# A change to a kernel

A Trainium2 kernel in Tile for eight cores. Each change is traced through the code before it is run; then its result is given, and at the end why.

## The inputs

From the reference program:

~~~python
kernel_name = 'mk_seq_preln_d1_jaxref_r8_ee266e'
~~~

The reference program's inputs, by name, type and shape, before any split over the cores:

~~~text
L0_attn_x: bfloat16 [16, 256, 256]
L0_attn_w_q_down: bfloat16 [192, 256]
L0_attn_q_norm_w: bfloat16 [192]
L0_attn_w_q_nope: bfloat16 [2048, 192]
L0_attn_w_q_rope: bfloat16 [1024, 192]
L0_attn_w_kv_down: bfloat16 [64, 256]
L0_attn_kv_norm_w: bfloat16 [64]
L0_attn_w_k_nope: bfloat16 [2048, 64]
L0_attn_w_v_up: bfloat16 [2048, 64]
L0_attn_w_k_rope: bfloat16 [64, 256]
L0_attn_w_o: bfloat16 [256, 2048]
L0_ffn_up_kernel: bfloat16 [256, 1024]
L0_ffn_up_bias: bfloat16 [1024]
L0_ffn_down_kernel: bfloat16 [1024, 256]
L0_ffn_down_bias: bfloat16 [256]
~~~

## The kernel

This version passes the check below.

~~~python
from contextlib import ExitStack
import numpy as np
import ml_dtypes
import concourse.bass as bass
import concourse.tile as tile
from concourse import mybir
from concourse.kernels.custom_comms.mesh import tile_mesh_allgather_device
ALL = ("core_a", "core_b", "hbm")
GROUPS = [list(range(8))]
F32 = mybir.dt.float32
BF = mybir.dt.bfloat16
I32 = mybir.dt.int32
U16 = mybir.dt.uint16
AF = mybir.ActivationFunctionType
OP = mybir.AluOpType
AX = mybir.AxisListType
SHIFT = 55.0
SCALE = 192.0 ** -0.5
def input_shard_spec():
    return {
        "L0_attn_x": (ALL, None, None),
        "L0_attn_w_v_up": (ALL, None),
        "L0_attn_w_o": (None, ALL),
        "L0_ffn_up_kernel": (None, ALL),
        "L0_ffn_down_kernel": (ALL, None),
    }
def _tables():
    inv = 1.0 / 10000.0 ** (np.arange(0, 64, 2, dtype=np.float32) / 64.0)
    fr = np.arange(256, dtype=np.float32)[:, None] * inv[None, :]
    cos, sin = np.cos(fr), np.sin(fr)
    q = np.stack([np.tile(cos.T, (4, 1)), np.tile(sin.T, (4, 1))], axis=1)
    k = np.stack([cos.reshape(2, 128, 32), sin.reshape(2, 128, 32)], axis=0)
    k = k.transpose(2, 1, 0, 3)
    k = np.ascontiguousarray(k).astype(np.float32).reshape(128, 128)
    first = np.concatenate([np.eye(128).astype(ml_dtypes.bfloat16).view(np.float32), k], axis=1)
    return np.ascontiguousarray(first), q.astype(ml_dtypes.bfloat16)
def kernel(tc, ins, outs):
    nc = tc.nc
    out = outs[0]
    x = ins["L0_attn_x"]
    cst_np, qtab_np = _tables()
    cst_d = nc.inline_tensor(cst_np, name="cst")
    qtab_d = nc.inline_tensor(qtab_np, name="qtab")
    with (
        tc.sbuf_pool(name="const", bufs=1) as cp,
        tc.sbuf_pool(name="work", bufs=2) as wk,
        ExitStack() as stack,
    ):
        early = ExitStack()
        banks = [early.enter_context(tc.psum_pool(name=f"bank{i}", bufs=1)) for i in range(8)]
        def C(shape, dt, name):
            return cp.tile(shape, dt, name=name)
        def bank(i, shape, dt, name):
            return banks[i].tile(shape, dt, name=name, tag="p")
        def psm(shape, dt, name):
            return pools["m"].tile(shape, dt, name=name, tag="m")
        def pso(shape, dt, name):
            return pools["o"].tile(shape, dt, name=name, tag="o")
        pools = {}
        cst = C([128, 192], F32, "cst")
        ident = cst[:, 0:64].bitcast(BF)
        ktab = cst[:, 64:192].rearrange("p (t c d) -> p t c d", t=2, c=2)
        x_sb = C([128, 4, 256], BF, "x_sb")
        natq = C([96, 2, 256], BF, "natq")
        natk = C([128, 256], BF, "natk")
        wqp = C([128, 3104], BF, "wq")
        wq = wqp[:, 0:3072].rearrange("p (h e q) -> p h e q", h=8, e=2)
        wk_ = C([128, 8, 2, 64], BF, "wk_")
        wr = C([128, 8, 192], BF, "wr")
        qtab = C([128, 2, 256], BF, "qtab_sb")
        nw = C([128, 256], BF, "nw")
        upb = C([8, 128], BF, "upb")
        upw = C([128, 2, 128], BF, "upw")
        dnw = C([128, 256], BF, "dnw")
        wv = C([128, 2, 64], BF, "wv")
        wo = C([128, 2, 256], BF, "wo")
        dbias = C([128, 256], BF, "dbias")
        def row(name, n):
            return ins[name][:].rearrange("(a b) -> a b", a=1).broadcast_to([128, n])
        xr = x[:, :, :].rearrange("b (s p) h -> p (b s) h", p=128)
        nc.sync.dma_start(out=x_sb[:, 0:2, :], in_=xr[:, 0:2, :])
        nc.scalar.dma_start(out=cst[:], in_=cst_d[:, :])
        nc.sync.dma_start(out=natq[:], in_=ins["L0_attn_w_q_down"][:, :].rearrange("(a p) h -> p a h", p=96))
        nc.sync.dma_start(out=natk[0:64, :], in_=ins["L0_attn_w_kv_down"][:, :])
        nc.sync.dma_start(out=natk[64:128, :], in_=ins["L0_attn_w_k_rope"][:, :])
        nc.sync.dma_start(out=wr[:], in_=ins["L0_attn_w_q_rope"][:, :].rearrange("(r j) q -> r j q", j=8))
        nc.sync.dma_start(out=x_sb[:, 2:4, :], in_=xr[:, 2:4, :])
        nc.sync.dma_start(out=wq, in_=ins["L0_attn_w_q_nope"][:, :].rearrange("(h p e) q -> p h e q", p=128, e=2))
        nc.sync.dma_start(out=wk_[:], in_=ins["L0_attn_w_k_nope"][:, :].rearrange("(h p e) q -> p h e q", p=128, e=2))
        nc.gpsimd.dma_start(out=nw[:, 0:192], in_=row("L0_attn_q_norm_w", 192))
        nc.gpsimd.dma_start(out=nw[:, 192:256], in_=row("L0_attn_kv_norm_w", 64))
        nc.gpsimd.dma_start(out=dnw[:], in_=ins["L0_ffn_down_kernel"][:, :])
        nc.gpsimd.dma_start(out=upw[:], in_=ins["L0_ffn_up_kernel"][:, :].rearrange("(k p) f -> p k f", p=128))
        nc.sync.dma_start(out=qtab[:], in_=qtab_d[:, :, :])
        nc.sync.dma_start(out=wo[:], in_=ins["L0_attn_w_o"][:, :].rearrange("(k p) v -> p k v", p=128))
        nc.sync.dma_start(out=wv[:], in_=ins["L0_attn_w_v_up"][:, :].rearrange("(h v) l -> v h l", v=128))
        nc.sync.dma_start(out=upb[:], in_=ins["L0_ffn_up_bias"][:].rearrange("(a b) -> a b", a=8))
        nc.sync.dma_start(out=dbias[:], in_=row("L0_ffn_down_bias", 256))
        nshift = C([128, 1], F32, "nshift")
        eps5 = C([128, 1], F32, "eps5")
        eps6 = C([128, 1], F32, "eps6")
        nhalf = C([128, 4], F32, "nhalf")
        kt_tok = C([128, 4, 129], BF, "kt_tok")
        st = C([128, 4, 6], F32, "st")
        mv = C([128, 4, 2], F32, "mv")
        rs1 = C([128, 4], F32, "rs1")
        xn = C([128, 4, 256], BF, "xn")
        xnT = C([128, 2, 512], BF, "xnT")
        cqT = C([96, 2, 512], BF, "cqT")
        Kp = C([128, 512], BF, "Kp")
        ss = C([128, 4, 2], F32, "ss")
        rr = C([128, 4, 2], F32, "rr")
        wT = C([128, 2, 320], BF, "wT")
        junk = C([128, 256], BF, "junk")
        R = C([96, 2, 2, 16, 4, 8], BF, "R")
        M = C([96, 2, 1024], BF, "M")
        vcol = C([128, 8], F32, "vcol")
        pack = C([128, 768], BF, "pack")
        pall = C([128, 8, 768], BF, "pall")
        Qps, abs_, t1s, t3s = [], [], [], []
        for b in range(2):
            Qps.append(C([128, 4, 4, 256], BF, f"Qp{b}"))
            abs_.append(C([128, 2, 4, 256], BF, f"ab{b}"))
            t1s.append(C([128, 4, 256], BF, f"t1{b}"))
            t3s.append(C([128, 4, 256], BF, f"t3{b}"))
        def rsqrt_cols(dst, src, n, eps):
            nc.gpsimd.tensor_scalar(dst, src, eps, None, op0=OP.add)
            nc.gpsimd.tensor_tensor(dst, dst, nhalf[:, 0:n], op=OP.pow)
        def rsqrt_act(dst, src, n, eps):
            lt = wk.tile([128, n], F32, name="lt")
            nc.scalar.activation(lt[:], src, AF.Ln, bias=(eps5 if eps == 1e-5 else eps6)[:], scale=1.0)
            nc.scalar.activation(dst, lt[:], AF.Exp, scale=-0.5)
        def ln1_stats(b, parts=(0, 1)):
            for i in parts:
                t = 2 * b + i
                nc.vector.bn_stats(st[:, t, :], x_sb[:, t, :])
                nc.vector.bn_aggr(mv[:, t, :], st[:, t, :])
        def ln1_apply(b):
            rsqrt_act(rs1[:, 2 * b:2 * b + 2], mv[:, 2 * b:2 * b + 2, 1], 2, 1e-5)
            for t in (2 * b, 2 * b + 1):
                nc.vector.tensor_scalar(xn[:, t, :], x_sb[:, t, :], mv[:, t, 0:1], rs1[:, t:t + 1], op0=OP.subtract, op1=OP.mult)
        def down_weights():
            for kk in range(2):
                p = bank(1 + kk, [128, 320], BF, "wTp")
                cs = slice(kk * 128, kk * 128 + 128)
                for a in range(2):
                    nc.tensor.transpose(p[:, a * 96:a * 96 + 96], natq[:, a, cs], ident[0:96, 0:96])
                nc.tensor.transpose(p[:, 192:320], natk[:, cs], ident)
                nc.scalar.copy(wT[:, kk, :], p[:])
        def x_transposed(b):
            p = bank(4, [128, 2, 256], BF, "xnTp")
            for i in range(2):
                for kk in range(2):
                    nc.tensor.transpose(p[:, kk, i * 128:i * 128 + 128], xn[:, 2 * b + i, kk * 128:kk * 128 + 128], ident)
            nc.vector.tensor_copy(xnT[:, :, b * 256:b * 256 + 256], p[:])
        def proj_mm(b, bk):
            prs = [bank(bk[i], [128, 256], F32, "pr")[:] for i in range(2)]
            pk = bank(bk[2], [128, 2, 64], F32, "prk")
            for i in range(2):
                t = 2 * b + i
                for kk in range(2):
                    nc.tensor.matmul(prs[i], lhsT=xnT[:, kk, t * 128:t * 128 + 128], rhs=wT[:, kk, 0:256], start=(kk == 0), stop=(kk == 1))
            for i in range(2):
                t = 2 * b + i
                for kk in range(2):
                    nc.tensor.matmul(pk[:, i, :], lhsT=xnT[:, kk, t * 128:t * 128 + 128], rhs=wT[:, kk, 256:320], start=(kk == 0), stop=(kk == 1))
            return prs, pk
        def proj_norm(b, prs):
            for i in range(2):
                t = 2 * b + i
                nc.scalar.activation(junk[:, 0:192], prs[i][:, 0:192], AF.Square, scale=192.0 ** -0.5, accum_out=ss[:, t, 0:1])
                nc.scalar.activation(junk[:, 192:256], prs[i][:, 192:256], AF.Square, scale=0.125, accum_out=ss[:, t, 1:2])
            s2 = ss[:, 2 * b:2 * b + 2, :].rearrange("p t c -> p (t c)")
            r2 = rr[:, 2 * b:2 * b + 2, :].rearrange("p t c -> p (t c)")
            rsqrt_act(r2, s2, 4, 1e-6)
        def rope_k(b, pk):
            m1 = wk.tile([128, 2, 2, 32], F32, name="m1")
            m2 = wk.tile([128, 2, 2, 32], F32, name="m2")
            for i in range(2):
                prk = pk[:, i, :].rearrange("p (a d) -> p a d", a=2)
                cosb = ktab[:, i, 0:1, :].broadcast_to([128, 2, 32])
                sinb = ktab[:, i, 1:2, :].broadcast_to([128, 2, 32])
                nc.vector.tensor_tensor(m1[:, i], prk, cosb, op=OP.mult)
                nc.vector.tensor_tensor(m2[:, i], prk, sinb, op=OP.mult)
            kk_ = kt_tok[:, 2 * b:2 * b + 2, :]
            nc.gpsimd.tensor_tensor(kk_[:, :, 0:32], m1[:, :, 0, :], m2[:, :, 1, :], op=OP.subtract)
            nc.gpsimd.tensor_tensor(kk_[:, :, 32:64], m1[:, :, 1, :], m2[:, :, 0, :], op=OP.add)
        cqs = [C([128, 192], BF, f"cq{t}") for t in range(4)]
        def latents_q(b, prs):
            for i in range(2):
                nc.vector.scalar_tensor_tensor(cqs[2 * b + i][:], prs[i][:, 0:192], rr[:, 2 * b + i, 0:1], nw[:, 0:192], op0=OP.mult, op1=OP.mult)
        def latents_qT(b, p2):
            for i in range(2):
                for c in range(2):
                    nc.tensor.transpose(p2[:, c, i * 128:i * 128 + 128], cqs[2 * b + i][:, c * 96:c * 96 + 96], ident)
            nc.vector.tensor_copy(cqT[:, :, b * 256:b * 256 + 256], p2[:])
        def latents_kv(b, prs):
            for i in range(2):
                t = 2 * b + i
                nc.vector.scalar_tensor_tensor(kt_tok[:, t, 64:128], prs[i][:, 192:256], rr[:, t, 1:2], nw[:, 192:256], op0=OP.mult, op1=OP.mult)
        def keys(b, p3):
            for i in range(2):
                nc.tensor.transpose(p3[:, i * 128:i * 128 + 128], kt_tok[:, 2 * b + i, 0:128], ident)
            nc.scalar.copy(Kp[:, b * 256:b * 256 + 256], p3[:])
        def rope_weights_mm(c, bk):
            pb = bank(bk, [96, 8, 128], BF, "pb")
            for j in range(8):
                nc.tensor.transpose(pb[:, j, :], wr[:, j, c * 96:c * 96 + 96], ident)
            return pb
        def rope_weights_out(c, a, pb, copy):
            sv = pb[:].rearrange("p j (h a d) -> p a h d j", h=16, a=2)
            copy(R[:, c, a], sv[:, a])
        def absorbed_weights(c, bk):
            pa = [bank(i, [128, 512], F32, "pa") for i in bk]
            for J in range(8):
                for e in range(2):
                    for h2 in range(2):
                        ps = slice(64 * h2, 64 * h2 + 64)
                        o = J * 384 + e * 192 + c * 96
                        nc.tensor.matmul(pa[h2][:, J * 64:J * 64 + 64], lhsT=wqp[ps, o:o + 128], rhs=wk_[ps, J, e, :], start=(e == 0), stop=(e == 1))
            Mv = M[:, c, :].rearrange("p (j h l) -> p j h l", j=8, h=2)
            for h2 in range(2):
                nc.scalar.copy(Mv[:, :, h2, :], pa[h2][0:96, :].rearrange("p (j l) -> p j l", j=8))
        def rope_mm(b, g, dst):
            bs = slice(b * 256, b * 256 + 256)
            for a in range(2):
                for c in range(2):
                    l = R[:, c, a, 4 * g:4 * g + 4].rearrange("p h d j -> p (h d j)")
                    nc.tensor.matmul(dst[:, a, :], lhsT=l, rhs=cqT[:, c, bs], start=(c == 0), stop=(c == 1))
            return dst
        def rope_out(b, g, dst):
            nc.scalar.copy(abs_[b][:, :, g, :], dst)
        def rope_rot(b, g2, eng=None):
            gs = slice(2 * g2, 2 * g2 + 2)
            A, B = abs_[b][:, 0, gs, :], abs_[b][:, 1, gs, :]
            t1, t3 = t1s[b], t3s[b]
            cosb = qtab[:, 0:1, :].broadcast_to([128, 2, 256])
            sinb = qtab[:, 1:2, :].broadcast_to([128, 2, 256])
            t2 = wk.tile([128, 2, 256], BF, name="t2")
            t4 = wk.tile([128, 2, 256], BF, name="t4")
            Q = Qps[b]
            first = b == 0 and g2 == 0
            eng = eng or nc.vector
            def place(a, e, ta, tb, op):
                for h4 in range(4):
                    ps = slice(32 * h4, 32 * h4 + 32)
                    dst = Q[32 * a:32 * a + 32, h4, gs, :]
                    if first:
                        (nc.gpsimd if h4 == 3 else nc.vector).tensor_tensor(dst, ta[ps, gs], tb[ps], op=op)
                    else:
                        if h4 == 0:
                            e.tensor_tensor(ta[:, gs], ta[:, gs], tb[:], op=op)
                        (nc.gpsimd if h4 % 2 else nc.sync).dma_start(out=dst, in_=ta[ps, gs])
            nc.vector.tensor_tensor(t1[:, gs], A, cosb, op=OP.mult)
            nc.vector.tensor_tensor(t2[:], B, sinb, op=OP.mult)
            if first:
                place(0, nc.vector, t1, t2, OP.subtract)
            eng.tensor_tensor(t3[:, gs], B, cosb, op=OP.mult)
            eng.tensor_tensor(t4[:], A, sinb, op=OP.mult)
            if not first:
                place(0, nc.vector, t1, t2, OP.subtract)
            place(1, eng, t3, t4, OP.add)
        def latent_mm(b, jj, dst):
            bs = slice(b * 256, b * 256 + 256)
            for j in range(2):
                J = jj * 2 + j
                for c in range(2):
                    nc.tensor.matmul(dst[:, j, :], lhsT=M[:, c, J * 128:J * 128 + 128], rhs=cqT[:, c, bs], start=(c == 0), stop=(c == 1))
            return dst
        def latent_out(b, jj, dst, copy):
            Q2 = Qps[b][:, :, jj, :].rearrange("p (j e) q -> p e j q", e=2)
            for e in range(2):
                copy(Q2[64:128, e], dst[64 * e:64 * e + 64])
        wt_ = C([128, 16, 32], BF, "wt_")
        wa = C([128, 16, 32], BF, "wa")
        qa = C([128, 16, 32], BF, "qa")
        hi = C([128, 512], BF, "hi")
        lo = C([128, 512], BF, "lo")
        lo2 = C([128, 512], BF, "lo2")
        g4 = C([128, 16, 32], BF, "g4")
        g5 = C([128, 4, 128], BF, "g5")
        sclb = C([128, 16], BF, "sclb")
        iscb = C([128, 16], BF, "iscb")
        g5f = g5[:].rearrange("p a b -> p (a b)").bitcast(U16)
        wtf = wt_[:].rearrange("p a b -> p (a b)").bitcast(U16)
        def quant_a():
            pq = bank(1, [128, 4, 128], BF, "pq")
            for kk in range(2):
                nc.tensor.transpose(pq[:, 2 + kk, :], dnw[:, kk * 128:kk * 128 + 128], ident)
            for kk in range(2):
                nc.tensor.transpose(pq[:, kk, :], upw[:, kk, :], ident)
            nc.vector.tensor_copy(wt_[:].rearrange("p a b -> p (a b)"), pq[:].rearrange("p a b -> p (a b)"))
        def quant_b():
            nc.vector.tensor_scalar(wa[:].rearrange("p a b -> p (a b)").bitcast(U16), wtf, 0x7FFF, None, op0=OP.bitwise_and)
            amax = C([128, 16], F32, "amax")
            nc.vector.tensor_reduce(amax[:], wa[:], axis=AX.X, op=OP.max)
            nc.vector.tensor_scalar(amax[:], amax[:], 1e-30, None, op0=OP.max)
            p2e = C([128, 16], F32, "p2e")
            nc.vector.tensor_scalar(p2e[:].bitcast(I32), amax[:].bitcast(I32), 0x7F800000, None, op0=OP.bitwise_and)
            nc.vector.tensor_scalar(sclb[:], p2e[:], 0.25, None, op0=OP.mult)
            isc = C([128, 16], F32, "isc")
            nc.vector.reciprocal(isc[:], sclb[:])
            nc.vector.tensor_copy(iscb[:], isc[:])
            nc.gpsimd.tensor_tensor(qa[:], wa[:], iscb[:].unsqueeze(2).broadcast_to([128, 16, 32]), op=OP.mult)
        def quant_c():
            qf = qa[:].rearrange("p a b -> p (a b)")
            nc.vector.tensor_scalar(lo[:], qf, 0.25, 0.5, op0=OP.is_ge, op1=OP.mult)
            nc.vector.tensor_scalar(lo2[:], qf, 0.75, 0.5, op0=OP.is_ge, op1=OP.mult)
            nc.vector.tensor_scalar(hi[:], qf, 1.0, None, op0=OP.max)
            nc.vector.tensor_scalar(hi[:].bitcast(U16), hi[:].bitcast(U16), 0x20, None, op0=OP.add)
            nc.vector.tensor_scalar(hi[:].bitcast(U16), hi[:].bitcast(U16), 0xFFC0, None, op0=OP.bitwise_and)
            nc.vector.tensor_scalar(hi[:], hi[:], 6.0, -1.0, op0=OP.min, op1=OP.add)
            nc.vector.tensor_scalar(g5f, wtf, 0x8000, None, op0=OP.bitwise_and)
            nc.gpsimd.tensor_tensor(lo[:], lo[:], lo2[:], op=OP.add)
            nc.gpsimd.tensor_tensor(hi[:], hi[:], lo[:], op=OP.add)
            nc.gpsimd.tensor_tensor(g4[:], hi[:].rearrange("p (a b) -> p a b", a=16), sclb[:].unsqueeze(2).broadcast_to([128, 16, 32]), op=OP.mult)
        def quant_d(pz):
            nc.vector.tensor_tensor(g5f, g5f, g4[:].rearrange("p a b -> p (a b)").bitcast(U16), op=OP.bitwise_or)
            for kk in range(4):
                nc.tensor.transpose(pz[:, kk, :], g5[:, kk, :], ident)
            nc.vector.tensor_copy(pack[:, 0:512], pz[:].rearrange("p a b -> p (a b)"))
        woT = C([128, 2, 256], BF, "woT")
        def value_weights_a(pw):
            for h in range(2):
                for kk in range(2):
                    nc.tensor.transpose(pw[:, h, kk * 128:kk * 128 + 128], wo[:, kk, h * 128:h * 128 + 128], ident)
            nc.vector.tensor_copy(woT[:], pw[:])
        def value_weights_b(pn):
            nc.tensor.matmul(pn[0:64, :], lhsT=wv[:, 0, :], rhs=woT[:, 0, :], start=True, stop=True)
            nc.tensor.matmul(pn[64:128, :], lhsT=wv[:, 1, :], rhs=woT[:, 1, :], start=True, stop=True)
            nc.scalar.copy(pack[:, 512:768], pn[:])
        def up_bias(vps):
            nc.tensor.transpose(vps[:], upb[:], ident[0:8, 0:8])
            nc.vector.tensor_copy(vcol[:], vps[:])
        warm = C([128, 512], BF, "warm")
        def keep_warm(n):
            pwm = bank(7, [128, 512], F32, "pwm")
            for _ in range(n):
                nc.tensor.matmul(pwm[:], lhsT=warm[:, 0:128], rhs=warm[:], start=True, stop=True)
        ET = mybir.EngineType
        stack.enter_context(tc.manual_schedule(engines={ET.PE, ET.Activation, ET.DVE, ET.Pool}))
        nc.scalar.preload_act_table_set("natural_log_exp_and_others")
        nc.vector.memset(warm[:], 0.0)
        nc.vector.memset(eps5[:], 1e-5)
        nc.vector.memset(eps6[:], 1e-6)
        nc.vector.memset(nshift[:], -SHIFT)
        nc.vector.memset(wqp[:, 3072:3104], 0.0)
        nc.gpsimd.memset(nhalf[:], -0.5)
        nc.gpsimd.memset(kt_tok[:, :, 128:129], 1.0)
        V = nc.vector.tensor_copy
        A = nc.scalar.copy
        HB = [128, 2, 256]
        keep_warm(5)
        ln1_stats(0)
        ln1_apply(0)
        down_weights()
        keep_warm(1)
        x_transposed(0)
        ln1_stats(1, (0,))
        pb0 = rope_weights_mm(0, 5)
        prs0, pk0 = proj_mm(0, (6, 3, 0))
        for a in range(2):
            rope_weights_out(0, a, pb0, V)
        ln1_stats(1, (1,))
        quant_a()
        pb1 = rope_weights_mm(1, 2)
        proj_norm(0, prs0)
        for a in range(2):
            rope_weights_out(1, a, pb1, A)
        keep_warm(2)
        latents_q(0, prs0)
        latents_qT(0, bank(4, [96, 2, 256], BF, "p2"))
        latents_kv(0, prs0)
        rope_k(0, pk0)
        ln1_apply(1)
        r0 = rope_mm(0, 0, bank(5, HB, F32, "pr2")[:])
        r1 = rope_mm(0, 1, bank(7, HB, F32, "pr2")[:])
        rope_out(0, 0, r0)
        rope_out(0, 1, r1)
        absorbed_weights(0, (1, 2))
        x_transposed(1)
        rope_rot(0, 0)
        absorbed_weights(1, (6, 3))
        keys(0, bank(0, [128, 256], BF, "p3"))
        r2 = rope_mm(0, 2, bank(5, HB, F32, "pr2")[:])
        r3 = rope_mm(0, 3, bank(7, HB, F32, "pr2")[:])
        rope_out(0, 2, r2)
        rope_out(0, 3, r3)
        l0 = latent_mm(0, 0, bank(1, HB, F32, "pl")[:])
        l1 = latent_mm(0, 1, bank(2, HB, F32, "pl")[:])
        latent_out(0, 0, l0, A)
        latent_out(0, 1, l1, A)
        prs1, pk1 = proj_mm(1, (4, 5, 3))
        proj_norm(1, prs1)
        rope_rot(0, 1)
        latents_q(1, prs1)
        latents_kv(1, prs1)
        rope_k(1, pk1)
        early.close()
        ps_s = stack.enter_context(tc.psum_pool(name="ps_s", bufs=2, reuse_waits="tile"))
        pools["o"] = stack.enter_context(tc.psum_pool(name="ps_o", bufs=1, reuse_waits="tile"))
        pools["m"] = stack.enter_context(tc.psum_pool(name="ps_m", bufs=2, reuse_waits="tile"))
        rl = C([128, 2, 4, 2, 4], F32, "rl")
        x2 = C([128, 4, 256], F32, "x2")
        xn2 = C([128, 4, 256], BF, "xn2")
        xn2T = C([128, 2, 512], BF, "xn2T")
        y = C([128, 4, 256], BF, "y")
        OT0 = C([128, 8, 256], BF, "OT0")
        OT1 = C([128, 8, 256], BF, "OT1")
        OTs = (OT0, OT1)
        Ps = {}
        Ons = {}
        def S(k, kt):
            b, g2, hp = k // 4, k % 4 // 2, k % 2
            if kt == 0:
                Ps[k] = wk.tile([128, 2, 2, 2, 256], BF, name="P", bufs=3)
            sc = ps_s.tile([128, 2, 512], F32, name="sc", tag="s")
            for i in range(2):
                nc.tensor.matmul(
                    sc[:, i, :], lhsT=Kp[:, b * 256 + kt * 128:b * 256 + kt * 128 + 128],
                    rhs=Qps[b][:, 2 * hp + i, 2 * g2:2 * g2 + 2, :].rearrange("p g q -> p (g q)"),
                    start=True, stop=True,
                )
            nc.scalar.activation(Ps[k][:, kt].rearrange("p h g q -> p (h g q)"), sc[:].rearrange("p h q -> p (h q)"), AF.Exp, bias=nshift[:], scale=SCALE)
        def AV(k):
            b, P = k // 4, Ps[k]
            Ons[k] = wk.tile([128, 2, 4, 64], BF, name="On", bufs=3)
            o = pso([128, 2, 512], F32, "o")
            ov = o[:, :, 0:260].rearrange("p t (h l) -> p t h l", h=4)
            for qt in range(2):
                for gi in range(2):
                    for hi_ in range(2):
                        for kt in range(2):
                            nc.tensor.matmul(
                                ov[:, qt, 2 * gi + hi_, :], lhsT=P[:, kt, hi_, gi, qt * 128:qt * 128 + 128],
                                rhs=kt_tok[:, 2 * b + kt, 64:129], start=(kt == 0), stop=(kt == 1),
                            )
            r = rl[:, b, k % 4, :, :]
            nc.vector.reciprocal(r, ov[:, :, :, 64])
            nc.vector.tensor_tensor(Ons[k][:], ov[:, :, :, 0:64], r.unsqueeze(3).broadcast_to([128, 2, 4, 64]), op=OP.mult)
        def T(k):
            b, g2, hp = k // 4, k % 4 // 2, k % 2
            pt = psm([128, 2, 2, 128], BF, "pt")
            for gi in range(2):
                for qt in range(2):
                    nc.tensor.transpose(pt[:, gi, qt, :], Ons[k][:, qt, 2 * gi:2 * gi + 2, :].rearrange("p h l -> p (h l)"), ident)
            OTv = OTs[b][:].rearrange("p (g h) q -> p g h q", h=2)
            nc.vector.tensor_copy(OTv[:, 2 * g2:2 * g2 + 2, hp, :], pt[:].rearrange("p j a q -> p j (a q)"))
        st2 = C([128, 4, 6], F32, "st2")
        mv2 = C([128, 4, 2], F32, "mv2")
        rs2 = C([128, 4], F32, "rs2")
        def oproj_mm(po, b, qt, J, first, last):
            nc.tensor.matmul(po, lhsT=OTs[b][:, J, qt * 128:qt * 128 + 128], rhs=pall[:, J, 512:768], start=first, stop=last)
        def oproj_group(po, k):
            g2, hp = k % 4 // 2, k % 2
            for qt in range(2):
                for gi in range(2):
                    oproj_mm(po[:, qt, :], 1, qt, 4 * g2 + 2 * gi + hp, k == 4 and gi == 0 and qt == 0, k == 7 and gi == 1 and qt == 1)
        def ln2_a(b, po, rsqrt):
            T = slice(2 * b, 2 * b + 2)
            nc.vector.tensor_tensor(x2[:, T, :], po[:], x_sb[:, T, :], op=OP.add)
            for t in (2 * b, 2 * b + 1):
                nc.vector.bn_stats(st2[:, t, :], x2[:, t, :])
            for t in (2 * b, 2 * b + 1):
                nc.vector.bn_aggr(mv2[:, t, :], st2[:, t, :])
            rsqrt(rs2[:, T], mv2[:, T, 1], 2, 1e-5)
            for t in (2 * b, 2 * b + 1):
                nc.vector.tensor_scalar(xn2[:, t, :], x2[:, t, :], mv2[:, t, 0:1], rs2[:, t:t + 1], op0=OP.subtract, op1=OP.mult)
            for t in (2 * b, 2 * b + 1):
                nc.gpsimd.tensor_tensor(x2[:, t, :], x2[:, t, :], dbias[:], op=OP.add)
        def ln2_b(b):
            p = psm([128, 2, 256], BF, "xnTp2")
            for qt in range(2):
                t = 2 * b + qt
                for kk in range(2):
                    nc.tensor.transpose(p[:, kk, qt * 128:qt * 128 + 128], xn2[:, t, kk * 128:kk * 128 + 128], ident)
            nc.vector.tensor_copy(xn2T[:, :, b * 256:b * 256 + 256], p[:])
        hTs = [C([128, 8, 256], BF, f"hT{b}") for b in range(2)]
        def up(b, f2, alloc):
            bs = slice(b * 256, b * 256 + 256)
            pu = alloc(HB, F32, "pu")
            for i in range(2):
                f = 2 * f2 + i
                for kk in range(2):
                    nc.tensor.matmul(pu[:, i, :], lhsT=pall[:, f, kk * 128:kk * 128 + 128], rhs=xn2T[:, kk, bs], start=(kk == 0), stop=(kk == 1))
            return pu
        def gelu(b, f2, pu):
            for i in range(2):
                f = 2 * f2 + i
                nc.scalar.activation(hTs[b][:, f, :], pu[:, i, :], AF.Gelu_apprx_tanh, bias=vcol[:, f:f + 1], scale=1.0)
        def down(b, pd, f2):
            for f in (2 * f2, 2 * f2 + 1):
                for qt in range(2):
                    nc.tensor.matmul(pd[:, qt, 0:256], lhsT=hTs[b][:, f, qt * 128:qt * 128 + 128], rhs=pall[:, f, 256:512], start=(f == 0), stop=(f == 7))
        def finish(b, pd):
            for qt in range(2):
                t = 2 * b + qt
                nc.vector.tensor_tensor(y[:, t, :], pd[:, qt, 0:256], x2[:, t, :], op=OP.add)
        S(0, 0)
        l2 = latent_mm(0, 2, psm(HB, F32, "pl")[:])
        S(0, 1)
        latent_out(0, 2, l2, A)
        l3 = latent_mm(0, 3, psm(HB, F32, "pl")[:])
        S(1, 0)
        latent_out(0, 3, l3, A)
        latents_qT(1, psm([96, 2, 256], BF, "p2"))
        r0 = rope_mm(1, 0, psm(HB, F32, "pr2")[:])
        S(1, 1)
        rope_out(1, 0, r0)
        AV(0)
        quant_b()
        r1 = rope_mm(1, 1, psm(HB, F32, "pr2")[:])
        S(2, 0)
        rope_out(1, 1, r1)
        T(0)
        r2 = rope_mm(1, 2, psm(HB, F32, "pr2")[:])
        S(2, 1)
        rope_out(1, 2, r2)
        AV(1)
        rope_rot(1, 0)
        r3 = rope_mm(1, 3, psm(HB, F32, "pr2")[:])
        S(3, 0)
        rope_out(1, 3, r3)
        T(1)
        quant_c()
        l0 = latent_mm(1, 0, psm(HB, F32, "pl")[:])
        S(3, 1)
        latent_out(1, 0, l0, A)
        AV(2)
        l1 = latent_mm(1, 1, psm(HB, F32, "pl")[:])
        latent_out(1, 1, l1, V)
        keys(1, psm([128, 256], BF, "p3"))
        T(2)
        rope_rot(1, 1)
        quant_d(psm([128, 4, 128], BF, "pz"))
        S(4, 0)
        AV(3)
        value_weights_a(psm([128, 2, 256], BF, "pw"))
        S(4, 1)
        T(3)
        value_weights_b(psm([128, 256], F32, "pn"))
        tile_mesh_allgather_device(tc, pall[:], pack[:], "R p f -> S p R f", replica_groups=GROUPS)
        l2 = latent_mm(1, 2, psm(HB, F32, "pl")[:])
        S(5, 0)
        latent_out(1, 2, l2, A)
        l3 = latent_mm(1, 3, psm(HB, F32, "pl")[:])
        S(5, 1)
        latent_out(1, 3, l3, V)
        AV(4)
        up_bias(psm([128, 8], BF, "vps"))
        S(6, 0)
        T(4)
        S(6, 1)
        AV(5)
        po0 = psm(HB, F32, "po")
        for qt in range(2):
            for J in range(8):
                oproj_mm(po0[:, qt, :], 0, qt, J, J == 0, J == 7)
        ln2_a(0, po0, rsqrt_act)
        S(7, 0)
        T(5)
        ln2_b(0)
        po1 = psm(HB, F32, "po")
        oproj_group(po1, 4)
        S(7, 1)
        AV(6)
        oproj_group(po1, 5)
        T(6)
        oproj_group(po1, 6)
        def s2(shape, dt, name):
            return ps_s.tile([128, 2, 512], dt, name=name, tag="s")[:, 0, :].rearrange("p (i q) -> p i q", i=2)
        us = [up(0, 0, s2)]
        AV(7)
        gelu(0, 0, us[0])
        us.append(up(0, 1, s2))
        gelu(0, 1, us[1])
        T(7)
        oproj_group(po1, 7)
        us.append(up(0, 2, s2))
        ln2_a(1, po1, rsqrt_cols)
        gelu(0, 2, us[2])
        us.append(up(0, 3, s2))
        gelu(0, 3, us[3])
        pd0 = pso([128, 2, 512], F32, "pd")
        for f2 in range(4):
            down(0, pd0, f2)
        ln2_b(1)
        finish(0, pd0)
        us = [up(1, 0, s2), up(1, 1, s2), up(1, 2, psm), up(1, 3, psm)]
        for f2 in range(4):
            gelu(1, f2, us[f2])
        pd1 = pso([128, 2, 512], F32, "pd")
        for f2 in range(4):
            down(1, pd1, f2)
        finish(1, pd1)
        yall = C([128, 8, 1024], BF, "yall")
        tile_mesh_allgather_device(tc, yall[:], y[:].rearrange("p t h -> p (t h)"), "R p f -> S p R f", replica_groups=GROUPS)
        for r in range(8):
            eng = nc.sync if r % 2 else nc.scalar
            eng.dma_start(
                out=out[2 * r:2 * r + 2, :, :].rearrange("b (s p) h -> p (b s) h", p=128),
                in_=yall[:, r, :].rearrange("p (t h) -> p t h", t=4),
            )
~~~

## The check

Each version is built for the chip and then run in the instruction-level simulator with its race detector on. The run must end, and the outputs must be finite and agree with the reference within bounds. A version can fail by a data race, a semaphore race, a deadlock, NaN or inf, wrong values, a read of memory that it has not written, or a refusal by the build. The simulator fills memory that was never written with NaN and refuses most reads of bytes that still belong to an earlier tile. Tile gives a tile its slot at its first write; tiles of one tag take their slots in the order in which the code first writes them, while other ready work may be reordered; a deadlock over slots is found when the kernel is built.

## Change 1, to the kernel above

~~~diff
--- before.py
+++ after.py
@@ -47,16 +47,22 @@
         ExitStack() as stack,
     ):
         early = ExitStack()
-        banks = [early.enter_context(tc.psum_pool(name=f"bank{i}", bufs=1)) for i in range(8)]
+        banks = {}
+        for name in ("o", "m0", "m1"):
+            banks[name] = stack.enter_context(tc.psum_pool(name=f"ps_{name}", bufs=1))
+        for name in ("s0", "s1", "s2", "s3"):
+            banks[name] = early.enter_context(tc.psum_pool(name=f"ps_{name}", bufs=1))
         def C(shape, dt, name):
             return cp.tile(shape, dt, name=name)
         def bank(i, shape, dt, name):
             return banks[i].tile(shape, dt, name=name, tag="p")
+        turn = [0]
+        held = [None]
         def psm(shape, dt, name):
-            return pools["m"].tile(shape, dt, name=name, tag="m")
+            turn[0] ^= 1
+            return bank(held[0] or ("m1", "m0")[turn[0]], shape, dt, name)
         def pso(shape, dt, name):
-            return pools["o"].tile(shape, dt, name=name, tag="o")
-        pools = {}
+            return bank("o", shape, dt, name)
         cst = C([128, 192], F32, "cst")
         ident = cst[:, 0:64].bitcast(BF)
         ktab = cst[:, 64:192].rearrange("p (t c d) -> p t c d", t=2, c=2)
@@ -141,21 +147,22 @@
                 nc.vector.tensor_scalar(xn[:, t, :], x_sb[:, t, :], mv[:, t, 0:1], rs1[:, t:t + 1], op0=OP.subtract, op1=OP.mult)
         def down_weights():
             for kk in range(2):
-                p = bank(1 + kk, [128, 320], BF, "wTp")
+                p = bank(("s0", "s1")[kk], [128, 320], BF, "wTp")
                 cs = slice(kk * 128, kk * 128 + 128)
                 for a in range(2):
                     nc.tensor.transpose(p[:, a * 96:a * 96 + 96], natq[:, a, cs], ident[0:96, 0:96])
                 nc.tensor.transpose(p[:, 192:320], natk[:, cs], ident)
                 nc.scalar.copy(wT[:, kk, :], p[:])
         def x_transposed(b):
-            p = bank(4, [128, 2, 256], BF, "xnTp")
+            p = bank("m0", [128, 2, 256], BF, "xnTp")
             for i in range(2):
                 for kk in range(2):
                     nc.tensor.transpose(p[:, kk, i * 128:i * 128 + 128], xn[:, 2 * b + i, kk * 128:kk * 128 + 128], ident)
             nc.vector.tensor_copy(xnT[:, :, b * 256:b * 256 + 256], p[:])
         def proj_mm(b, bk):
-            prs = [bank(bk[i], [128, 256], F32, "pr")[:] for i in range(2)]
-            pk = bank(bk[2], [128, 2, 64], F32, "prk")
+            pr = pso([128, 2, 512], F32, "pr")
+            prs = [pr[:, i, 0:256] for i in range(2)]
+            pk = bank(bk, [128, 2, 64], F32, "prk")
             for i in range(2):
                 t = 2 * b + i
                 for kk in range(2):
@@ -211,7 +218,7 @@
             sv = pb[:].rearrange("p j (h a d) -> p a h d j", h=16, a=2)
             copy(R[:, c, a], sv[:, a])
         def absorbed_weights(c, bk):
-            pa = [bank(i, [128, 512], F32, "pa") for i in bk]
+            pa = bk()
             for J in range(8):
                 for e in range(2):
                     for h2 in range(2):
@@ -239,7 +246,7 @@
             t2 = wk.tile([128, 2, 256], BF, name="t2")
             t4 = wk.tile([128, 2, 256], BF, name="t4")
             Q = Qps[b]
-            first = b == 0 and g2 == 0
+            first = False
             eng = eng or nc.vector
             def place(a, e, ta, tb, op):
                 for h4 in range(4):
@@ -271,6 +278,10 @@
             Q2 = Qps[b][:, :, jj, :].rearrange("p (j e) q -> p e j q", e=2)
             for e in range(2):
                 copy(Q2[64:128, e], dst[64 * e:64 * e + 64])
+        def latent_pair_out(b, p, dst, copy):
+            Q2 = Qps[b][:, :, 2 * p:2 * p + 2, :].rearrange("p (j e) g q -> p e g j q", e=2)
+            for e in range(2):
+                copy(Q2[64:128, e], dst[64 * e:64 * e + 64])
         wt_ = C([128, 16, 32], BF, "wt_")
         wa = C([128, 16, 32], BF, "wa")
         qa = C([128, 16, 32], BF, "qa")
@@ -284,7 +295,7 @@
         g5f = g5[:].rearrange("p a b -> p (a b)").bitcast(U16)
         wtf = wt_[:].rearrange("p a b -> p (a b)").bitcast(U16)
         def quant_a():
-            pq = bank(1, [128, 4, 128], BF, "pq")
+            pq = bank("s0", [128, 4, 128], BF, "pq")
             for kk in range(2):
                 nc.tensor.transpose(pq[:, 2 + kk, :], dnw[:, kk * 128:kk * 128 + 128], ident)
             for kk in range(2):
@@ -334,7 +345,7 @@
             nc.vector.tensor_copy(vcol[:], vps[:])
         warm = C([128, 512], BF, "warm")
         def keep_warm(n):
-            pwm = bank(7, [128, 512], F32, "pwm")
+            pwm = bank("m1", [128, 512], F32, "pwm")
             for _ in range(n):
                 nc.tensor.matmul(pwm[:], lhsT=warm[:, 0:128], rhs=warm[:], start=True, stop=True)
         ET = mybir.EngineType
@@ -357,49 +368,50 @@
         keep_warm(1)
         x_transposed(0)
         ln1_stats(1, (0,))
-        pb0 = rope_weights_mm(0, 5)
-        prs0, pk0 = proj_mm(0, (6, 3, 0))
+        pb0 = rope_weights_mm(0, "s2")
+        prs0, pk0 = proj_mm(0, "s3")
         for a in range(2):
             rope_weights_out(0, a, pb0, V)
         ln1_stats(1, (1,))
         quant_a()
-        pb1 = rope_weights_mm(1, 2)
+        pb1 = rope_weights_mm(1, "s1")
         proj_norm(0, prs0)
         for a in range(2):
             rope_weights_out(1, a, pb1, A)
         keep_warm(2)
         latents_q(0, prs0)
-        latents_qT(0, bank(4, [96, 2, 256], BF, "p2"))
+        latents_qT(0, bank("m0", [96, 2, 256], BF, "p2"))
         latents_kv(0, prs0)
         rope_k(0, pk0)
         ln1_apply(1)
-        r0 = rope_mm(0, 0, bank(5, HB, F32, "pr2")[:])
-        r1 = rope_mm(0, 1, bank(7, HB, F32, "pr2")[:])
+        r0 = rope_mm(0, 0, bank("s2", HB, F32, "pr2")[:])
+        r1 = rope_mm(0, 1, bank("m1", HB, F32, "pr2")[:])
         rope_out(0, 0, r0)
         rope_out(0, 1, r1)
-        absorbed_weights(0, (1, 2))
+        def m_pair():
+            t = pso([128, 2, 512], F32, "pa")
+            return [t[:, 0], t[:, 1]]
+        absorbed_weights(0, m_pair)
         x_transposed(1)
         rope_rot(0, 0)
-        absorbed_weights(1, (6, 3))
-        keys(0, bank(0, [128, 256], BF, "p3"))
-        r2 = rope_mm(0, 2, bank(5, HB, F32, "pr2")[:])
-        r3 = rope_mm(0, 3, bank(7, HB, F32, "pr2")[:])
+        absorbed_weights(1, lambda: [bank(n, [128, 512], F32, "pa")[:] for n in ("s0", "s3")])
+        keys(0, bank("s1", [128, 256], BF, "p3"))
+        r2 = rope_mm(0, 2, bank("s2", HB, F32, "pr2")[:])
+        r3 = rope_mm(0, 3, bank("m1", HB, F32, "pr2")[:])
         rope_out(0, 2, r2)
         rope_out(0, 3, r3)
-        l0 = latent_mm(0, 0, bank(1, HB, F32, "pl")[:])
-        l1 = latent_mm(0, 1, bank(2, HB, F32, "pl")[:])
+        prs1, pk1 = proj_mm(1, "m0")
+        proj_norm(1, prs1)
+        rope_rot(0, 1)
+        l0 = latent_mm(0, 0, bank("s0", HB, F32, "pl")[:])
+        l1 = latent_mm(0, 1, bank("s3", HB, F32, "pl")[:])
         latent_out(0, 0, l0, A)
         latent_out(0, 1, l1, A)
-        prs1, pk1 = proj_mm(1, (4, 5, 3))
-        proj_norm(1, prs1)
-        rope_rot(0, 1)
         latents_q(1, prs1)
         latents_kv(1, prs1)
         rope_k(1, pk1)
         early.close()
         ps_s = stack.enter_context(tc.psum_pool(name="ps_s", bufs=2, reuse_waits="tile"))
-        pools["o"] = stack.enter_context(tc.psum_pool(name="ps_o", bufs=1, reuse_waits="tile"))
-        pools["m"] = stack.enter_context(tc.psum_pool(name="ps_m", bufs=2, reuse_waits="tile"))
         rl = C([128, 2, 4, 2, 4], F32, "rl")
         x2 = C([128, 4, 256], F32, "x2")
         xn2 = C([128, 4, 256], BF, "xn2")
@@ -413,7 +425,7 @@
         def S(k, kt):
             b, g2, hp = k // 4, k % 4 // 2, k % 2
             if kt == 0:
-                Ps[k] = wk.tile([128, 2, 2, 2, 256], BF, name="P", bufs=3)
+                Ps[k] = wk.tile([128, 2, 2, 2, 256], BF, name="P", bufs=4)
             sc = ps_s.tile([128, 2, 512], F32, name="sc", tag="s")
             for i in range(2):
                 nc.tensor.matmul(
@@ -497,57 +509,57 @@
                 t = 2 * b + qt
                 nc.vector.tensor_tensor(y[:, t, :], pd[:, qt, 0:256], x2[:, t, :], op=OP.add)
         S(0, 0)
-        l2 = latent_mm(0, 2, psm(HB, F32, "pl")[:])
+        l2 = latent_mm(0, 2, bank("m1", HB, F32, "pl")[:])
+        latents_qT(1, pso([96, 2, 256], BF, "p2"))
+        quant_b()
+        latent_out(0, 2, l2, A)
         S(0, 1)
-        latent_out(0, 2, l2, A)
-        l3 = latent_mm(0, 3, psm(HB, F32, "pl")[:])
+        l3 = latent_mm(0, 3, bank("m0", HB, F32, "pl")[:])
+        r01 = pso([128, 2, 2, 256], F32, "pr2")
+        for i in range(2):
+            rope_mm(1, i, r01[:, i])
+        nc.scalar.copy(abs_[1][:, :, 0:2, :].rearrange("p a g q -> p g a q"), r01[:])
+        latent_out(0, 3, l3, A)
         S(1, 0)
-        latent_out(0, 3, l3, A)
-        latents_qT(1, psm([96, 2, 256], BF, "p2"))
-        r0 = rope_mm(1, 0, psm(HB, F32, "pr2")[:])
+        rope_rot(1, 0)
+        r2 = rope_mm(1, 2, bank("m1", HB, F32, "pr2")[:])
+        r3 = rope_mm(1, 3, bank("m0", HB, F32, "pr2")[:])
+        rope_out(1, 2, r2)
+        rope_out(1, 3, r3)
         S(1, 1)
-        rope_out(1, 0, r0)
+        quant_c()
+        rope_rot(1, 1, nc.gpsimd)
+        l01 = pso([128, 2, 2, 256], F32, "pl")
+        for i in range(2):
+            latent_mm(1, i, l01[:, i])
+        latent_pair_out(1, 0, l01, A)
+        keys(1, bank("m1", [128, 256], BF, "p3"))
+        S(2, 0)
+        quant_d(bank("m0", [128, 4, 128], BF, "pz"))
+        value_weights_a(bank("m1", [128, 2, 256], BF, "pw"))
+        S(2, 1)
         AV(0)
-        quant_b()
-        r1 = rope_mm(1, 1, psm(HB, F32, "pr2")[:])
-        S(2, 0)
-        rope_out(1, 1, r1)
+        value_weights_b(bank("m0", [128, 256], F32, "pn"))
+        tile_mesh_allgather_device(tc, pall[:], pack[:], "R p f -> S p R f", replica_groups=GROUPS)
+        l2 = latent_mm(1, 2, bank("m1", HB, F32, "pl")[:])
+        S(3, 0)
+        latent_out(1, 2, l2, A)
         T(0)
-        r2 = rope_mm(1, 2, psm(HB, F32, "pr2")[:])
-        S(2, 1)
-        rope_out(1, 2, r2)
         AV(1)
-        rope_rot(1, 0)
-        r3 = rope_mm(1, 3, psm(HB, F32, "pr2")[:])
-        S(3, 0)
-        rope_out(1, 3, r3)
+        S(3, 1)
+        l3 = latent_mm(1, 3, psm(HB, F32, "pl")[:])
+        latent_out(1, 3, l3, A)
+        AV(2)
         T(1)
-        quant_c()
-        l0 = latent_mm(1, 0, psm(HB, F32, "pl")[:])
-        S(3, 1)
-        latent_out(1, 0, l0, A)
-        AV(2)
-        l1 = latent_mm(1, 1, psm(HB, F32, "pl")[:])
-        latent_out(1, 1, l1, V)
-        keys(1, psm([128, 256], BF, "p3"))
+        S(4, 0)
         T(2)
-        rope_rot(1, 1)
-        quant_d(psm([128, 4, 128], BF, "pz"))
-        S(4, 0)
+        S(4, 1)
         AV(3)
-        value_weights_a(psm([128, 2, 256], BF, "pw"))
-        S(4, 1)
+        up_bias(psm([128, 8], BF, "vps"))
+        S(5, 0)
         T(3)
-        value_weights_b(psm([128, 256], F32, "pn"))
-        tile_mesh_allgather_device(tc, pall[:], pack[:], "R p f -> S p R f", replica_groups=GROUPS)
-        l2 = latent_mm(1, 2, psm(HB, F32, "pl")[:])
-        S(5, 0)
-        latent_out(1, 2, l2, A)
-        l3 = latent_mm(1, 3, psm(HB, F32, "pl")[:])
         S(5, 1)
-        latent_out(1, 3, l3, V)
         AV(4)
-        up_bias(psm([128, 8], BF, "vps"))
         S(6, 0)
         T(4)
         S(6, 1)
@@ -560,7 +572,8 @@
         S(7, 0)
         T(5)
         ln2_b(0)
-        po1 = psm(HB, F32, "po")
+        po1 = bank("m0", HB, F32, "po")
+        held[0] = "m1"
         oproj_group(po1, 4)
         S(7, 1)
         AV(6)
@@ -578,6 +591,7 @@
         oproj_group(po1, 7)
         us.append(up(0, 2, s2))
         ln2_a(1, po1, rsqrt_cols)
+        held[0] = None
         gelu(0, 2, us[2])
         us.append(up(0, 3, s2))
         gelu(0, 3, us[3])
~~~

### Trace

1. The diff, hunk by hunk.
- Pools: `bank0..7` become `o`, `m0`, `m1` (on `stack`) and `s0..s3` (on `early`), each `bufs=1`, tag "p". `psm` alternates m0/m1 through `turn`, overridden by `held`; `pso` uses "o".
- `down_weights`, `x_transposed`, `quant_a`, `keep_warm`: new bank names. `proj_mm`: both `pr` halves sit in one [128,2,512] tile.
- `absorbed_weights`: takes a callable. `first = False`. New `latent_pair_out`.
- Early order: `proj_mm(1,"m0")` moves before the b=0 latents 0 and 1.
- "P" goes from `bufs=3` to 4.
- Main order: r01 and l01 are paired tiles in "o"; quantization and the first gather move earlier; `rope_rot(1, 1, nc.gpsimd)`.
- Tail: `po1` is pinned to m0, and `held` is "m1" until `ln2_a(1,...)`.

2. PSUM space. The largest "o" tile is 2*512*4 = 4096 bytes, two banks. m0 and m1 hold at most 2048 bytes (HB in F32), as do s0..s3. That is 2+2+4 = 8 banks. After `early.close()`, `ps_s` needs 2*4096 bytes, the four banks of s0..s3. `early` was entered after o/m0/m1, so it closes from the top. Exactly eight banks both times.

3. SBUF. P is 2*2*2*256*2 = 4096 bytes, so one more buffer adds 4 KiB. The large tiles (pall 12288, yall 16384, Qp 16384, ab 8192, t1/t3 8192, OT 8192, hT 8192, P 16384, quantization 8192, the rest about 62 KiB) come to about 165 thousand bytes, against roughly 208 KiB usable in the Trainium skill's SBUF page. It fits with tens of KiB spare.

4. Does any early bank get a new writer on PE before its old reader in program order? The four compute engines are held to program order, so each reuse is walked.
- m1: pwm, pwm, pwm (no readers), r1 (ACT), r3 after `rope_out(0, 1, r1)`.
- m0: xnT0 (DVE), p2 (DVE), xnT1 (DVE), prk1 (DVE in `rope_k(1)`).
- s0: wTp (ACT), pq (DVE), pa (ACT), l0. s1: wTp, pb1 (ACT), p3. s2: pb0 (DVE), r0, r2. s3: prk0 (DVE), pa, l1.
- o: pr0 (ACT, DVE until `latents_kv(0, prs0)`), pa pair (ACT), pr1.
Every reader is issued before the next writer, and no reader needs that writer. For example, `absorbed_weights(0, m_pair)` follows `latents_kv(0, prs0)`. No cycle.

5. Does the merged `pr` or the pa pair damage accumulation? `pr[:, i, 0:256]` starts at bytes 0 and 2048, separate banks, so a `start` clears only its own half, which agrees with the Trainium skill's PSUM page on the zero region. In `absorbed_weights` the h2 groups interleave, but `t[:, 0]` and `t[:, 1]` are separate banks; within one bank, J's e=0 and e=1 finish before J+1 starts. `pa[h2][0:96, :]` receives a [128,512] view either way. The groups are sound.

6. `first = False` for b=0, g2=0: are the four placements still written before use? At h4=0 the whole `ta[:, gs]` is formed, then DMAs write `Q[32a:32a+32, h4, 0:2, :]` for h4 = 0..3, a = 0,1: all of rows 0:64. Rows 64:128 for g 0 and 1 come from l0 and l1. `S(0,0)` follows both in program order, and Tile tracks the DMA dependency. Sources and targets lie in SBUF.

7. Main phase, "o": pr1, p2, r01, l01, AV(0).. p2 is written after `latents_kv(1, prs1)`; its DVE copy stands before `quant_b()`. r01 follows that copy; l01 follows the ACT copy of r01; AV(0) follows `latent_pair_out(1, 0, l01, A)`. PE reaches `S(2,0)` and `S(2,1)` in between, whose sc slots need only earlier exps. The order is acyclic.

8. Index check of the paired copies. `rope_mm(1, i, r01[:, i])` writes [a,q] at g=i, so r01 is [g,a,q]; the output `abs_[1][:, :, 0:2, :]` permuted to "p g a q" has the same shape [128,2,2,256]. Each half is one bank; `start` on a=1 comes after a=0 is finished. For `latent_pair_out`, Q2 is [p,e,g,j,q]; `Q2[64:128, e]` is [64,2,2,256] as g,j,q, and l01 is [g=i, j, q]. Head 2j+e matches `latent_out`. Three free dimensions, ACT reading PSUM and writing SBUF: legal. All of r01 and l01 is written before the read.

9. m1 and m0 in the main phase.
- m1: l2 (ACT), r2 (ACT), p3 (ACT), pw (DVE), l2 of b=1 (ACT).
- m0: prk1 (DVE), l3 (ACT), r3 (ACT), pz (DVE), pn (ACT).
The first `psm` call is T(0): `turn` becomes 1, so m0, after pn. Then l3 m1, T(1) m0, T(2) m1, vps m0, T(3) m1, T(4) m0, po0 m1, T(5) m0, `ln2_b(0)` m1. Each previous reader is earlier: l3 after `latent_out(1, 2, l2, A)`, po0 after T(3)'s copy, `ln2_b(0)` after the x2 add in `ln2_a(0,...)`.

10. Can po1 be overwritten or lose its bits? It takes m0 after T(5)'s copy. T(6) and T(7) go to m1 through `held`, one after the other, so nothing else enters m0 while po1 accumulates. Its single start (k=4, gi=0, qt=0) clears the bank; qt=1's first write finds clear bits and overwrites. T(7) leaves `turn` at 0, so `ln2_b(1)` takes m0 after po1's add, up(1,2) m1, up(1,3) m0 after the xn2T copy. Sound.

11. Data needs of the reordered S, AV and T. P tiles: P0..P3 occupy four slots; P4 is written at S(4,0), after AV(0); P6 follows AV(2). On has three slots: AV(3) needs T(0) gone, AV(4) T(1), AV(5) T(2), all earlier. S(4,0) needs Qp1 g 0:2 (l01, `rope_rot(1, 0)`) and Kp from `keys(1,...)`, both earlier. S(6,0) needs g 2:4: l2, l3 and `rope_rot(1, 1, nc.gpsimd)`, all earlier. po0 needs T(0..3) and pall.

12. GpSimd operands in `rope_rot(1, 1, nc.gpsimd)`: `abs_`, `qtab`, `t3`, `t4` are all SBUF, so the skill's bar on GpSimd touching PSUM is not met. Pool order is quant_c's g4, then rope; DVE's `quant_d` needs g4 only. Does the earlier gather read an unfinished `pack`? Columns 0:512 come from `quant_d`, 512:768 from `value_weights_b`, both before the call. The gather's internals are not printed.

13. Leftover names: `pools` has no remaining use; the indices 0..7 passed to `bank` are all renamed in the calls above. After `early.close()`, only `o`, `m0` and `m1` are asked for.

14. Weighing. No fault was found. The riskiest new access is po1 accumulating in m0 while `psm` tiles come and go; `held[0] = "m1"` closes it. Next is the single-slot reuse of "o", closed by program order. A remaining risk is unseen allocator behaviour when `ps_s` replaces s0..s3. The forecast is a pass.

Verdict before the run: it passes the check (chance of passing: 86 in 100).

### Result

The version passed the check.

## Why change 1 passed

A near version deadlocked:

~~~text
concourse.bass_interp.DeadlockException: Deadlock detected!
Tile pt_1003 (needed by I-1004, InstMatmult from kernel.py::457) is waiting for a slot of tag 'p' of pool 'ps_m0' (bufs=1); all of that tag's slots are held by po_926.
If the tiles on a line above must be live at the same time, raise bufs= for their tag or give some of them another tag.
Core 0, ins I-1005, InstMatmult from kernel.py::457 deadlocked waiting for instruction I-1004, InstMatmult from kernel.py::457 to start in instruction I-1005
Core 0, ins I-1006, InstMatmult from kernel.py::457 deadlocked waiting for instruction I-1004, InstMatmult from kernel.py::457 to start in instruction I-1006
[cut]
~~~

From that version to this one:

~~~diff
--- before.py
+++ after.py
@@ -58,7 +58,8 @@
             return banks[i].tile(shape, dt, name=name, tag="p")
         turn = [0]
+        held = [None]
         def psm(shape, dt, name):
             turn[0] ^= 1
-            return bank(("m1", "m0")[turn[0]], shape, dt, name)
+            return bank(held[0] or ("m1", "m0")[turn[0]], shape, dt, name)
         def pso(shape, dt, name):
             return bank("o", shape, dt, name)
@@ -572,5 +573,6 @@
         T(5)
         ln2_b(0)
-        po1 = psm(HB, F32, "po")
+        po1 = bank("m0", HB, F32, "po")
+        held[0] = "m1"
         oproj_group(po1, 4)
         S(7, 1)
@@ -590,4 +592,5 @@
         us.append(up(0, 2, s2))
         ln2_a(1, po1, rsqrt_cols)
+        held[0] = None
         gelu(0, 2, us[2])
         us.append(up(0, 3, s2))
~~~

The place that could most easily have broken is `po1`. It is written by `oproj_group(po1, 4)` and stays live until `ln2_a(1, po1, rsqrt_cols)`. Before that, T(6) and T(7) must each take a PSUM tile through `psm`, and `oproj_group(po1, 7)` reads what T(7) copies into `OT1`.

The near version took `po1` from `psm` too. Counting calls from T(0) (T(0), l3, T(1), T(2), `vps`, T(3), T(4), `po0`, T(5), `ln2_b(0)`), `po1` is the 11th and gets m0, T(6) the 12th gets m1, T(7) the 13th gets m0. That pool has one slot. T(7)'s tile waits for `po1`, whose last accumulation waits for T(7). The message says so: `pt_1003` waits for tag 'p' of `ps_m0`, "all of that tag's slots are held by po_926".

Here `po1 = bank("m0", HB, F32, "po")` pins it and `held[0] = "m1"` sends T(6) and T(7) to m1, each emptied by its DVE copy. In the kernel before the change, `ps_m` had `bufs=2` under one tag, so T(6) and T(7) could use the slot that `po1` did not hold. The deciding rule, from the code and the message: with `bufs=1`, a tile waits for the previous tile of its tag to be released. The near deadlock arises at build time and reaches no chip.

The trace in hindsight. The forecast was right. Step 10 decided it: it put T(6) and T(7) in m1 and `po1` alone in m0, and recounted the turns after them correctly. It asked about overwriting and lost bits, while the near version shows the danger was a slot deadlock: in a one-slot pool a later tile waits for `po1` to be released, so it cannot overwrite it.

Step 12's "DVE's `quant_d` needs g4 only" holds only for what Pool produces: `quant_d` also reads `g5f`, written by DVE in `quant_c`, earlier on the same engine, so nothing changes.

Step 4 rests on `manual_schedule` holding engine order, whose definition is not printed, and step 12 leaves the gather's internals open. Step 14's doubt about `ps_s` replacing s0..s3 is settled for the build and simulator by the pass.

To carry over. When a pool with several slots is split into one-slot banks taken by turns, list each tile taken while a long accumulator is live, and check that none lands on the accumulator's bank if the accumulation still needs that tile's result, or if the tile's first write stands ahead of the accumulation's remaining matmuls on an engine held to program order.
